# A change to a kernel

A Trainium2 kernel in raw Bass. Each change is traced through the code before it is run; then its result is given, and at the end why.

## The inputs

From the reference program:

~~~python
kernel_name = 'mk_conv_seq_d4_conv_nchw256_r4_bf6723'
~~~

The reference program's inputs, by name, type and shape:

~~~text
x: float32 [16, 64, 32, 32]
L0_conv_w_qkv: float32 [768, 64]
L0_conv_w_proj: float32 [64, 256]
L0_conv_b_proj: float32 [64]
L0_conv_g1: float32 [64]
L0_conv_beta1: float32 [64]
L0_conv_g2: float32 [64]
L0_conv_beta2: float32 [64]
L0_conv_w1: float32 [256, 64]
L0_conv_b1: float32 [256]
L0_conv_w2: float32 [64, 256]
L0_conv_b2: float32 [64]
L1_conv_w1: float32 [64, 64, 3, 3]
L1_conv_g1: float32 [64]
L1_conv_b1: float32 [64]
L1_conv_m1: float32 [64]
L1_conv_v1: float32 [64]
L1_conv_w2: float32 [64, 64, 3, 3]
L1_conv_g2: float32 [64]
L1_conv_b2: float32 [64]
L1_conv_m2: float32 [64]
L1_conv_v2: float32 [64]
L2_conv_weight: float32 [1, 64, 1, 1]
L2_conv_bias: float32 [1, 64, 1, 1]
L3_conv_ln_w: float32 [64]
L3_conv_ln_b: float32 [64]
L3_conv_W_in: float32 [256, 64]
L3_conv_conv_w: float32 [128, 4]
L3_conv_conv_b: float32 [128]
L3_conv_W_x: float32 [36, 128]
L3_conv_W_dt: float32 [128, 4]
L3_conv_b_dt: float32 [128]
L3_conv_A_log: float32 [128, 16]
L3_conv_Dp: float32 [128]
L3_conv_W_out: float32 [64, 128]
~~~

## The kernel

This version passes the check below. Parts that the changes do not touch are left out, as marked.

~~~python
from contextlib import ExitStack
import concourse.bass as bass
from concourse import mybir
ALU = mybir.AluOpType
ACT = mybir.ActivationFunctionType
F32 = mybir.dt.float32
BF16 = mybir.dt.bfloat16
AX_X = mybir.AxisListType.X
P = 128
NB, C, IMG = 16, 64, 32
S = IMG * IMG
HALF = S // 2
# ... lines 13 to 15 left out
HEADS, DH = 8, 32
INNER = HEADS * DH
GH = P // DH
GROUPS = HEADS // GH
SCALE = float(DH) ** -0.5
KB = S // P
FLIGHT = 4
def for_both_images(vector):
    return vector.rearrange("(a c o) -> a c o", a=1, o=1).broadcast_to([2, C, 1])
def layer_norm_phase(nc, sem, x_d, gain, shift, mean_m, out_d):
    with ExitStack() as ctx:
# ... lines 27 to 31 left out
        xn = sb("ln_xn", [P, FLIGHT, S])
# ... lines 33 to 46 left out
        def _(sp):
# ... lines 48 to 53 left out
            for n, v in enumerate((gain, shift)):
# ... lines 55 to 65 left out
                    for h in range(2):
                        m = nc.tensor.matmul(stats[u][:, h * HALF:(h + 1) * HALF], mm[:], x[:, u, h * HALF:(h + 1) * HALF],
                                             start=True, stop=True)
                    m.then_inc(mean_done, 1)
                for u in range(FLIGHT):
                    pe.wait_ge(sq_done, FLIGHT * i + u + 1)
                    for h in range(2):
                        m = nc.tensor.matmul(stats[u][:, h * HALF:(h + 1) * HALF], mm[:], sq[:, u, h * HALF:(h + 1) * HALF],
                                             start=True, stop=True)
                    m.then_inc(var_done, 1)
        @block.scalar
        def _(act):
            nc.scalar.preload_act_table_set("natural_log_exp_and_others")
            act.wait_ge(eps_set, 1)
            act.sem_inc(ln_done, FLIGHT)
            with act.Fori(0, ROUNDS) as i:
                for u in range(FLIGHT):
                    act.wait_ge(xc_done, FLIGHT * i + u + 1 + FLIGHT)
                    nc.scalar.activation(sq[:, u, :], xc[:, u, :], ACT.Square).then_inc(sq_done, 1)
                for u in range(FLIGHT):
                    act.wait_ge(var_done, FLIGHT * i + u + 1)
                    act.wait_ge(xhat_done, FLIGHT * i + u + 1)
                    nc.scalar.activation(rstd[:, u, :], stats[u][:], ACT.Ln, bias=eps[:]).then_inc(ln_done, 1)
                    act.wait_ge(ln_done, FLIGHT * i + u + 1 + FLIGHT)
                    nc.scalar.activation(rstd[:, u, :], rstd[:, u, :], ACT.Exp, scale=-0.5).then_inc(rstd_done, 1)
        @block.vector
        def _(dve):
            nc.vector.memset(eps[:], EPS).then_inc(eps_set, 1)
            dve.sem_inc(xc_done, FLIGHT)
            dve.sem_inc(xhat_done, FLIGHT)
            dve.wait_ge(consts_in, 3 * DMA)
            with dve.Fori(0, ROUNDS) as i:
                for u in range(FLIGHT):
                    dve.wait_ge(mean_done, FLIGHT * i + u + 1)
                    nc.vector.tensor_tensor(xc[:, u, :], x[:, u, :], stats[u][:], ALU.subtract).then_inc(xc_done, 1)
                for u in range(FLIGHT):
                    dve.wait_ge(rstd_done, FLIGHT * i + u + 1)
                    dve.wait_ge(xn_free, FLIGHT * i + u + 1)
                    nc.vector.tensor_tensor(xn[:, u, :], xc[:, u, :], rstd[:, u, :], ALU.mult).then_inc(xhat_done, 1)
                    dve.wait_ge(xhat_done, FLIGHT * i + u + 1 + FLIGHT)
                    nc.vector.tensor_scalar(xn[:, u, :], xn[:, u, :], gb[:, 0:1], gb[:, 1:2], ALU.mult, ALU.add).then_inc(xn_done, 1)
        @block.gpsimd
        def _(pool):
            pool.sem_inc(xn_free, FLIGHT)
            with pool.Fori(0, ROUNDS) as i:
                for u in range(FLIGHT):
                    pool.wait_ge(xn_done, FLIGHT * i + u + 1)
                    pool.dma_start(ov[bass.ds(FLIGHT * i + u, 1)].rearrange("a p s -> (a p) s"), xn[:, u, :])\
                        .then_inc(stored[u // 2], DMA)
                    if u % 2:
                        pool.wait_ge(stored[u // 2], 2 * (i + 1) * DMA)
                        pool.sem_inc(xn_free, 2)
# ... lines 118 to 128 stand in the diff
    def executed(stage, kind, which, s):
        ahead = kind in MADE_AHEAD or (kind == "turn" and which == 0) or (kind == "max" and s >= LATE)
        if stage == "lead":
            return ahead
        if stage == "last":
# ... lines 134 to 146 stand in the diff
    N_EXTRA = {stage: len(us) - N_MAX[stage] for stage, us in UNITS.items()}
    def stage_before(stage, grp):
        if stage == "first":
            return "lead"
        return "first" if isinstance(grp, int) and grp == 1 else "mid"
    def counted_before(n, grp):
        if isinstance(grp, int) and grp <= 0:
            return n["lead"] * (grp + 1)
        return n["lead"] + n["first"] + n["mid"] * (grp - 1)
    def unit_count(stage, grp, unit):
        is_max = unit[1] == "max"
        same = [u for u in UNITS[stage] if (u[1] == "max") == is_max]
        return counted_before(N_MAX if is_max else N_EXTRA, grp) + same.index(unit) + 1
    def unit_of(stage, kind, which, s=None):
        return next(u for u in UNITS[stage] if u[1:3] == (kind, which) and s in (None, u[0]))
    def same_bank_before(stage, grp, unit):
        at = UNITS[stage].index(unit)
        for u in reversed(UNITS[stage][:at]):
            if u[3] == unit[3]:
                return stage, grp, u
        if stage == "lead":
            return None
        was = stage_before(stage, grp)
        return was, grp - 1, [u for u in UNITS[was] if u[3] == unit[3]][-1]
    with ExitStack() as ctx:
        sb = lambda name, shape, dt=F32: ctx.enter_context(nc.sbuf_tensor(name, shape, dt))
        ps = lambda name, shape: ctx.enter_context(nc.psum_tensor(name, shape, F32))
        xn = sb("at_xn", [P, S])
        w = sb("at_w", [P, 3 * INNER])
        ident = sb("at_ident", [P, P], BF16)
        ones = sb("at_ones", [P, P])
        ones_bf = sb("at_ones_bf", [P, P], BF16)
        QT = sb("at_QT", [P, 2, S])
        KT = sb("at_KT", [P, 2, S])
        QH = sb("at_QH", [P, 2, S], BF16)
        KH = sb("at_KH", [P, 2, S], BF16)
        V = sb("at_V", [P, 2, KB, P])
        probs = sb("at_probs", [P, KB, GH, HALF])
        prob_sums = sb("at_prob_sums", [P, 2, GH, HALF])
        pmax = sb("at_pmax", [P, KB, GH, 2])
        negm = sb("at_negm", [P, KB, GH, DH], BF16)
        nrow = sb("at_nrow", [P, 2, HALF], BF16)
        lden = sb("at_lden", [P, HALF])
        rden = sb("at_rden", [P, HALF])
        raw = sb("at_raw", [P, 2, HALF])
        att = sb("at_att", [P, 2, HALF])
        sc = ps("at_sc", [P, GH, HALF])
        ring = ps("at_ring", [P, SLOTS, HALF])
        O = ps("at_O", [P, HALF])
        names = ("consts_in", "consts_set", "xn_in", "max_ready", "max_done", "extra_ready", "extra_done", "cast_done",
                 "negm_done", "sc_ready", "exp_done", "pv_done", "pool_sums", "lden_done", "rden_done", "od_free", "att_done")
        (consts_in, consts_set, xn_in, max_ready, max_done, extra_ready, extra_done, cast_done, negm_done, sc_ready,
         exp_done, pv_done, pool_sums, lden_done, rden_done, od_free, att_done) = (sem(f"at_{n}") for n in names)
        att_stored = [sem(f"at_att_stored{n}") for n in range(2)]
        block = ctx.enter_context(nc.Block())
        def hs(h):
            return slice(h * HALF, (h + 1) * HALF)
        def blk(k):
            return slice(k * P, (k + 1) * P)
        def head(h):
            return slice(h * DH, (h + 1) * DH)
        def first_groups(grp):
            return isinstance(grp, int) and grp <= 0
        def casts(grp, kind, which):
            return 4 * (grp + 1) + 2 * which + "qk".index(kind) + 1
        def image_loop(eng, period):
            period(0, 0, "first")
# ... lines 214 to 217 left out
            period(NG - 2, 0, "mid")
            period(NG - 1, 1, "last")
        @block.sync
        def _(sp):
            for rows in (slice(0, C), slice(C, P)):
                sp.dma_start(w[rows, :], wqkvT).then_inc(consts_in, DMA)
            sp.dma_start(ident[:], ident_bf).then_inc(consts_in, DMA)
            def load_x(b):
                for rows in (slice(0, C), slice(C, P)):
                    sp.dma_start(xn[rows, :], xn_d[bass.ds(b, 1)].rearrange("a c s -> (a c) s")).then_inc(xn_in, DMA)
            def store(b, g, half):
                sp.wait_ge(att_done, 2 * (GROUPS * b + g) + half + 1)
                sp.dma_start(attn_d[bass.ds(b, 1), g * P:(g + 1) * P, hs(half)].rearrange("a c s -> (a c) s"),
                             att[:, half, :]).then_inc(att_stored[half], DMA)
            def image(b, stage):
                if stage != "first":
                    store(b - 1, 1, 1)
                if stage != "last":
                    at = "first" if stage == "first" else "mid"
                    sp.wait_ge(extra_ready, unit_count(at, GROUPS * b, unit_of(at, "v", 1)))
                    load_x(b + 1)
                store(b, 0, 0)
                store(b, 0, 1)
                store(b, 1, 0)
            load_x(0)
            image(0, "first")
            with sp.Fori(0, NB // 2 - 1) as i:
                for n in range(2):
                    image(2 * i + 1 + n, "mid")
            image(NB - 1, "last")
            store(NB - 1, 1, 1)
            for half in range(2):
                sp.wait_ge(att_stored[half], NG * DMA)
        @block.tensor
        def _(pe):
            pe.wait_ge(consts_in, 3 * DMA)
            pe.wait_ge(consts_set, 3)
            def wait_for_bank(stage, grp, unit):
                before = same_bank_before(stage, grp, unit)
                if before:
                    pe.wait_ge(max_done if before[2][1] == "max" else extra_done, unit_count(*before))
                    if before[2][1] in "qk":
                        pe.wait_ge(cast_done, casts(before[1], *before[2][1:3]))
            def maxima(stage, grp, par, s, heads):
                later, quad = max_quad(s)
                if not executed(stage, "max", heads[0], s):
                    return
                p = par if later == 0 else 1 - par
                if quad == 0 and heads[0] == 0:
                    pe.wait_ge(cast_done, 4 * (grp + later) + 4)
                for h in heads:
                    unit = unit_of(stage, "max", h, s)
# ... lines 270 to 301 stand in the diff
                unit = unit_of(stage, "turn", half)
                wait_for_bank(stage, grp, unit)
                pe.wait_ge(negm_done, 2 * (grp + 1 - half) + half + 1)
                for k in range(KB // 2):
# ... lines 306 to 325 stand in the diff
                if kb == 0:
                    at = stage if half else stage_before(stage, grp)
                    pe.wait_ge(extra_done, unit_count(at, grp if half else grp - 1, unit_of(at, "turn", half)))
                for h in range(GH):
                    if h % 2 == 0 and not (stage == "first" and s == 0):
                        pe.wait_ge(exp_done, 2 * (STEPS * grp + s - 1) + h // 2 + 1)
                    nc.tensor.matmul(sc[:, h, :], KT[head(h), par, blk(kb)], QT[head(h), par, hs(half)], start=True, stop=False)
                for h in range(GH):
                    row = slice(h * DH, h * DH + 1)
                    m = nc.tensor.matmul(sc[:, h, :], ones_bf[row, :], nrow[row, half, :], start=False, stop=True)
                    if h % 2:
                        m.then_inc(sc_ready, 1)
            def values(grp, par, s):
                half, kb = divmod(s, KB)
                if kb == 0 and not (isinstance(grp, int) and grp == 0 and half == 0):
                    pe.wait_ge(od_free, 2 * grp + half)
                for h in range(GH):
                    m = nc.tensor.matmul(O[head(h), :], V[:, par, kb, head(h)], probs[:, kb, h, :],
                                         start=(kb == 0), stop=(kb == KB - 1))
                m.then_inc(pv_done, 1)
            def period(grp, par, stage):
# ... lines 347 to 369 stand in the diff
                    values(grp, par, STEPS - 1)
                    D = ring[:, 0, :]
                    pe.wait_ge(max_done, counted_before(N_MAX, grp) + N_MAX["last"])
                    pe.wait_ge(extra_done, counted_before(N_EXTRA, grp) + N_EXTRA["last"])
                    pe.wait_ge(pool_sums, SUMMED * 2 * NG)
                    srcs = [probs[:, k, :, :] for k in range(SUMMED + 1, KB)] + [prob_sums[:, 1, :, :]]
                    for n, src in enumerate(srcs):
                        for h in range(GH):
                            m = nc.tensor.matmul(D[head(h), :], ones[:, head(h)], src[:, h, :],
                                                 start=(n == 0), stop=(n == len(srcs) - 1))
                    m.then_inc(extra_ready, 1)
            pe.wait_ge(xn_in, 2 * DMA)
            period(-1, 1, "lead")
            image_loop(pe, period)
        @block.scalar
        def _(act):
            nc.scalar.preload_act_table_set("natural_log_exp_and_others")
            def take(stage, grp, unit, to, func=ACT.Copy):
                act.wait_ge(extra_ready, unit_count(stage, grp, unit))
                nc.scalar.activation(to, ring[:, unit[3], :], func).then_inc(extra_done, 1)
            def take_out(grp, half):
                act.wait_ge(pv_done, STEPS * grp + KB * (half + 1))
                if not (isinstance(grp, int) and grp == 0):
                    act.wait_ge(att_done, 2 * grp + half - 1)
                nc.scalar.activation(raw[:, half, :], O[:], ACT.Copy).then_inc(od_free, 1)
            def reciprocal(count):
                act.wait_ge(extra_done, count)
                nc.scalar.activation(rden[:], lden[:], ACT.Exp, scale=-1.0).then_inc(rden_done, 1)
            def period(grp, par, stage):
                for s in range(STEPS):
                    half, kb = divmod(s, KB)
                    if stage != "lead":
                        if not (stage == "first" and half == 0):
                            act.wait_ge(pv_done, STEPS * grp + s - KB + 1)
                            if kb <= SUMMED:
                                act.wait_ge(pool_sums, SUMMED * (2 * grp + half - 1) + max(kb, 1))
                        for pair in range(2):
                            act.wait_ge(sc_ready, 2 * (STEPS * grp + s) + pair + 1)
                            two = slice(2 * pair, 2 * pair + 2)
                            nc.scalar.activation(probs[:, kb, two, :].rearrange("p h q -> p (h q)"),
                                                 sc[:, two, :].rearrange("p h q -> p (h q)"), ACT.Exp,
# ... lines 411 to 418 stand in the diff
                        if kind in "qk":
                            take(stage, grp, unit, {"q": QT, "k": KT}[kind][:, 1 - par, hs(which)])
                        elif kind == "v":
                            if which == 0 and stage != "lead" and stage != "first":
                                act.wait_ge(pv_done, STEPS * grp)
                            take(stage, grp, unit, V[:, 1 - par, which::2, :])
                        elif kind == "turn":
                            take(stage, grp, unit, nrow[:, which, :])
                        else:
                            if not (stage == "first"):
                                act.wait_ge(rden_done, 2 * (grp - which) + which)
                            take(stage, grp, unit, lden[:], ACT.Ln)
                            if not (stage == "first"):
                                act.wait_ge(att_done, 2 * (grp - which) + which)
                            reciprocal(unit_count(stage, grp, unit))
                if stage == "last":
                    count = counted_before(N_EXTRA, grp) + N_EXTRA["last"] + 1
                    act.wait_ge(extra_ready, count)
                    act.wait_ge(rden_done, 2 * NG - 1)
                    nc.scalar.activation(lden[:], ring[:, 0, :], ACT.Ln).then_inc(extra_done, 1)
                    take_out(grp, 1)
                    act.wait_ge(att_done, 2 * NG - 1)
                    reciprocal(count)
            period(-1, 1, "lead")
            image_loop(act, period)
        @block.vector
        def _(dve):
            nc.vector.memset(ones[:], 1.0).then_inc(consts_set, 1)
            nc.vector.memset(ones_bf[:], 1.0).then_inc(consts_set, 1)
            nc.vector.memset(negm[:], 0.0).then_inc(consts_set, 1)
            dve.wait_ge(consts_set, 3)
            def reduce(stage, grp, s, heads):
                if not executed(stage, "max", heads[0], s):
                    return
                _, quad = max_quad(s)
                for h in heads:
                    unit = unit_of(stage, "max", h, s)
                    dve.wait_ge(max_ready, unit_count(stage, grp, unit))
                    nc.vector.tensor_reduce(pmax[:, quad // 2, h, quad % 2:quad % 2 + 1], ring[:, unit[3], :], AX_X, ALU.max,
                                            negate=True).then_inc(max_done, 1)
            def combine(stage, grp, s, half):
                if not executed(stage, "turn", half, s):
                    return
# ... lines 462 to 479 stand in the diff
                    if s == LATE + KB - 1:
                        combine(stage, grp, s, 0)
            period(-1, 1, "lead")
            image_loop(dve, period)
        @block.gpsimd
        def _(pool):
            def normalise(grp, half):
                pool.wait_ge(rden_done, 2 * grp + half + 1)
                pool.wait_ge(od_free, 2 * grp + half + 1)
                if not (isinstance(grp, int) and grp == 0):
                    pool.wait_ge(att_stored[half], grp * DMA)
                nc.gpsimd.tensor_tensor(att[:, half, :], rden[:], raw[:, half, :], ALU.mult).then_inc(att_done, 1)
# ... lines 492 to 504 stand in the diff
def feed_forward_conv_phase(nc, sem, attn_d, x_d, wpT, b_proj, g2, beta2, w1T, b1, w2T, b2, mean_m,
                            c1, bn1, c2, bn2, out_d, total):
    ROUNDS = PAIRS // 2
    FF = w1T.shape[1]
    M = FF // P
    PADDED = IMG + 2
    KH = 3
    with ExitStack() as ctx:
        sb = lambda name, shape, dt=F32: ctx.enter_context(nc.sbuf_tensor(name, shape, dt))
        mm = sb("fc_mm", [P, P])
        wp = sb("fc_wp", [P, GROUPS, C])
        w1 = sb("fc_w1", [P, 2, FF])
        w2 = sb("fc_w2", [P, M, C])
        cw = sb("fc_cw", [P, 2, 2 * KH, C])
        cols = sb("fc_cols", [P, 12])
        b1c = sb("fc_b1c", [P, M])
        bn = sb("fc_bn", [P, 8])
        eps = sb("fc_eps", [P, 1])
        acc = sb("fc_acc", [P, 2])
        att = sb("fc_att", [P, 2, 2, GROUPS, S])
        x = sb("fc_x", [P, 2, S])
        y = sb("fc_y", [P, 2, S])
        yc = sb("fc_yc", [P, 2, S])
        sq = sb("fc_sq", [P, 2, S])
        rstd = sb("fc_rstd", [P, 2, S])
        yn = sb("fc_yn", [P, 2, S])
        hid = sb("fc_hid", [P, 2, 2, M, S])
        y2 = sb("fc_y2", [P, 2, S])
        pad1 = sb("fc_pad1", [P, 2, 2, PADDED, PADDED])
        pad2 = sb("fc_pad2", [P, 2, 2, PADDED, PADDED])
        res = sb("fc_res", [P, 2, S])
        out = sb("fc_out", [P, 2, S])
        A = [ctx.enter_context(nc.psum_tensor(f"fc_A{u}", [P, S], F32)) for u in range(2)]
        B = [ctx.enter_context(nc.psum_tensor(f"fc_B{u}", [P, S], F32)) for u in range(2)]
        (cleared, eps_set, first_in, consts_in, vectors_in, bn_ln, bn_inv, bn_tmp, bn_done, proj_done, y_done, mean_done, yc_done, sq_done, var_done,
         ln_done, rstd_done, xhat_done, yn_done, ff1_done, relu_done, ff2_done, y2_done, pad1_first, pad1_second, conv1_done, c1_done, pad2_second,
         conv2_done, res_done, out_done, out_free, total_done) = (
            sem(f"fc_{n}") for n in ("cleared", "eps_set", "first_in", "consts_in", "vectors_in", "bn_ln", "bn_inv", "bn_tmp", "bn_done", "proj_done", "y_done",
                                     "mean_done", "yc_done", "sq_done", "var_done", "ln_done", "rstd_done", "xhat_done",
                                     "yn_done", "ff1_done", "relu_done", "ff2_done", "y2_done", "pad1_first", "pad1_second",
                                     "conv1_done", "c1_done", "pad2_second",
                                     "conv2_done", "res_done", "out_done", "out_free", "total_done"))
        in_sem = [sem(f"fc_in{u}") for u in range(2)]
        stored = [sem(f"fc_stored{u}") for u in range(2)]
        block = ctx.enter_context(nc.Block())
        xv = x_d.rearrange("(p b) c s -> p (b c) s", b=2)
        ov = out_d.rearrange("(p b) c s -> p (b c) s", b=2)
        av = attn_d.rearrange("(p b) (g q) s -> p b g q s", b=2, q=P)
        vectors = [b_proj, g2, beta2, b2, *bn1, *bn2]
        N_MATRICES, N_VECTORS = 1 + 2 + 2 * 3, M + len(vectors)
        def hs(h):
            return slice(h * HALF, (h + 1) * HALF)
        def first(t, u, b):
            return t[0:C, u, b, 1:1 + IMG, 1:1 + IMG]
        def second(t, u, b):
            return t[C:P, u, b, 1:1 + IMG, 0:IMG]
        def lines(h):
            return slice(h * IMG // 2, (h + 1) * IMG // 2)
        def rows(b):
            return slice(b * C, (b + 1) * C)
# ... lines 565 to 573 left out
        def _(sp):
# ... lines 575 to 585 left out
            for b in range(2):
                sp.dma_start(w1[rows(b), b, :], w1T).then_inc(consts_in, DMA)
            sp.dma_start(w2[:], w2T.rearrange("(m p) c -> p m c", p=P)).then_inc(consts_in, DMA)
            for n, c in enumerate((c1, c2)):
                taps = c.rearrange("i (y x) o -> i y x o", y=KH)
                for x_tap, to in enumerate((cw[0:C, n, 0:KH, :], cw[C:P, n, 0:KH, :], cw[0:C, n, KH:, :])):
                    sp.dma_start(to, taps[:, :, x_tap, :]).then_inc(consts_in, DMA)
# ... lines 593 to 597 left out
        def _(pe):
            pe.sem_inc(proj_done, 2)
            pe.wait_ge(first_in, 2 * DMA)
            def statistics(dst, src, u, done):
                for h in range(2):
                    m = nc.tensor.matmul(dst[u][:, hs(h)], mm[:], src[:, u, hs(h)], start=True, stop=True)
                m.then_inc(done, 1)
            def conv(dst, src, n, u, h):
                for t in range(2 * KH):
                    y0, x0 = h * IMG // 2 + t % KH, 2 * (t // KH)
                    for b in range(2):
                        m = nc.tensor.matmul(dst[u][rows(b), hs(h)], cw[:, n, t, :],
                                             src[:, u, b, y0:y0 + IMG // 2, x0:x0 + IMG],
                                             start=(t == 0), stop=(t == 2 * KH - 1))
                return m
            def project(i, u):
                pe.wait_ge(in_sem[u], (i + 1) * (2 * GROUPS + 1) * DMA)
                pe.wait_ge(c1_done, 4 * i + 2 * u + 2)
                for h in range(2):
                    for g in range(GROUPS):
                        for b in range(2):
                            m = nc.tensor.matmul(A[u][rows(b), hs(h)], wp[:, g, :], att[:, u, b, g, hs(h)],
                                                 start=(g == 0), stop=(g == GROUPS - 1))
                m.then_inc(proj_done, 1)
# ... lines 622 to 627 left out
            def hidden(i, u):
                pe.wait_ge(yn_done, 2 * i + u + 1)
                for t in range(2 * M):
# ... lines 631 to 633 left out
                    for h in range(2):
                        m = nc.tensor.matmul(dst[u][:, hs(h)], w1[:, t // M, (t % M) * P:(t % M + 1) * P], yn[:, u, hs(h)],
                                             start=True, stop=True)
                    m.then_inc(ff1_done, 1)
            def second_layer(i, u):
                pe.wait_ge(relu_done, (2 * i + u + 1) * 2 * M)
                for h in range(2):
                    for m in range(M):
                        for b in range(2):
                            k = nc.tensor.matmul(B[u][rows(b), hs(h)], w2[:, m, :], hid[:, u, b, m, hs(h)],
                                                 start=(m == 0), stop=(m == M - 1))
                k.then_inc(ff2_done, 1)
            def a_pass(back, front):
                i, u = back
                if front:
                    project(*front)
# ... lines 650 to 664 left out
            for stage in (project, means, variances):
# ... lines 666 to 672 left out
        def _(act):
# ... lines 674 to 694 left out
            def pad(i, u):
                act.wait_ge(y2_done, 2 * i + u + 1)
                for b in range(2):
                    m = nc.scalar.activation(first(pad1, u, b), img(y2[rows(b), u, :]), ACT.Copy)
                m.then_inc(pad1_first, 1)
            def relu_conv1(i, u, h):
                act.wait_ge(conv1_done, 4 * i + 2 * u + h + 1)
                for b in range(2):
                    m = nc.scalar.activation(first(pad2, u, b)[:, lines(h), :], img(A[u][rows(b), :])[:, lines(h), :],
                                             ACT.Relu, bias=bn[rows(b), 2:3], scale=bn[rows(b), 1:2])
# ... lines 705 to 724 left out
        def _(dve):
            dve.sem_inc(y_done, 2)
            nc.vector.memset(eps[:], EPS).then_inc(eps_set, 1)
            for b in range(2):
                nc.vector.memset(w1[rows(1 - b), b, :], 0.0).then_inc(cleared, 1)
            for n in range(2):
                nc.vector.memset(cw[C:P, n, KH:, :], 0.0).then_inc(cleared, 1)
# ... lines 732 to 755 left out
            def add_y(i, u):
# ... lines 757 to 760 left out
                for b in range(2):
                    m = nc.vector.tensor_copy(second(pad1, u, b), img(y2[rows(b), u, :]))
                m.then_inc(pad1_second, 1)
            def copy_conv1(i, u, h):
                dve.wait_ge(c1_done, 4 * i + 2 * u + h + 5)
                for b in range(2):
                    m = nc.vector.tensor_copy(second(pad2, u, b)[:, lines(h), :], first(pad2, u, b)[:, lines(h), :])
# ... lines 768 to 790 left out
        def _(pool):
            pool.sem_inc(out_free, 2)
            for n, v in enumerate(vectors):
# ... lines 794 to 938 left out
def whiten_norm_phase(nc, sem, x, wm, weight, bias, ln_w, ln_b, mean_m, xw_d, xn_d):
    ROUNDS = PAIRS // FLIGHT
    with ExitStack() as ctx:
# ... lines 942 to 946 left out
        xn = sb("wn_xn", [P, FLIGHT, S])
# ... lines 948 to 950 left out
        bank = [ctx.enter_context(nc.psum_tensor(f"wn_bank{u}", [P, S], F32)) for u in range(FLIGHT)]
# ... lines 952 to 960 left out
        def _(sp):
            for n, v in enumerate((weight, bias, ln_w, ln_b)):
                sp.dma_start(cols[:, n:n + 1], for_both_images(v)).then_inc(consts_in, DMA)
            sp.dma_start(mm[:], mean_m).then_inc(consts_in, DMA)
            for dst in (xw_d, xn_d):
                sp.dma_start(dst[NB], x[0:C, 0, :]).then_inc(filled, DMA)
            sp.wait_ge(filled, 2 * DMA)
        @block.tensor
        def _(pe):
            pe.wait_ge(consts_in, 5 * DMA)
            with pe.Fori(0, ROUNDS) as i:
                for n, (src, done) in enumerate(((x, white_done), (xw, mean_done), (sq, var_done))):
                    for u in range(FLIGHT):
                        if n == 0:
                            pe.wait_ge(ln_done, FLIGHT * i + u + 1)
                        elif n == 1:
# ... lines 977 to 980 left out
                        for h in range(2):
                            hs = slice(h * HALF, (h + 1) * HALF)
                            m = nc.tensor.matmul(bank[u][:, hs], (wm if n == 0 else mm)[:], moving[:, hs], start=True, stop=True)
# ... lines 984 to 999 left out
        def _(dve):
            nc.vector.memset(eps[:], EPS).then_inc(eps_set, 1)
            dve.wait_ge(consts_in, 5 * DMA)
            with dve.Fori(0, ROUNDS) as i:
# ... lines 1004 to 1011 left out
                for u in range(FLIGHT):
                    dve.wait_ge(rstd_done, FLIGHT * i + u + 1)
                    nc.vector.tensor_tensor(xn[:, u, :], xc[:, u, :], rstd[:, u, :], ALU.mult).then_inc(xhat_done, 1)
                    dve.wait_ge(xhat_done, FLIGHT * i + u + 1)
                    nc.vector.tensor_scalar(xn[:, u, :], xn[:, u, :], cols[:, 2:3], cols[:, 3:4], ALU.mult, ALU.add)\
                        .then_inc(xn_done, 1)
        @block.gpsimd
        def _(pool):
            pool.sem_inc(free, FLIGHT)
            with pool.Fori(0, ROUNDS) as i:
                for u in range(FLIGHT):
                    pool.wait_ge(xn_done, FLIGHT * i + u + 1)
                    for dst, src in ((xw_d, xw), (xn_d, xn)):
# ... lines 1025 to 1029 left out
def state_space_phase(nc, sem, xn_d, xw_d, w_inT, conv_w, conv_b, w_xT, w_dtT, b_dt, a_log, d_p, w_outT,
                      select_m, ident_m, out_d):
    DI, KC = conv_w.shape
    N = a_log.shape[1]
    R = w_dtT.shape[0]
# ... lines 1035 to 1037 left out
    with ExitStack() as ctx:
        sb = lambda name, shape, dt=F32: ctx.enter_context(nc.sbuf_tensor(name, shape, dt))
        ps = lambda name: ctx.enter_context(nc.psum_tensor(name, [P, S], F32))
# ... lines 1041 to 1046 left out
        w_out = sb("ss_w_out", [P, C])
        select = sb("ss_select", [3 * 2 * N, 2 * N, P], BF16)
        ident = sb("ss_ident", [P, P])
        xn = sb("ss_xn", [P, S])
        xw = sb("ss_xw", [C, 2, S])
# ... lines 1052 to 1069 left out
        res = sb("ss_res", [C, S])
# ... lines 1071 to 1080 left out
        def hs(h):
            return slice(h * HALF, (h + 1) * HALF)
# ... lines 1083 to 1090 left out
        def _(sp):
            def load(dst, src, b, done):
                sp.dma_start(dst, src[bass.ds(b, 1)].rearrange("a c s -> (a c) s")).then_inc(done, DMA)
            sp.dma_start(w_in[0:C, :], w_inT).then_inc(xn_in, DMA)
            load(xn[0:C, :], xn_d, 0, xn_in)
            sp.dma_start(cw[:], conv_w).then_inc(consts_in, DMA)
            for n, v in enumerate((conv_b, b_dt, d_p)):
# ... lines 1098 to 1108 left out
            def image(b, par):
                sp.wait_ge(gate_done, b + 1)
                load(xn[0:C, :], xn_d, b + 1, xn_in)
# ... lines 1112 to 1126 left out
        def _(pe):
            pe.wait_ge(cleared, 3)
            def unit(b, par, k):
                if k == 0:
# ... lines 1131 to 1134 left out
                    for h in range(2):
                        m = nc.tensor.matmul(aux[:, hs(h)], w_in[:, 0:DI], xn[:, hs(h)], start=True, stop=True)
                elif k == 1:
                    pe.wait_ge(xpad_done, b + 1)
                    for h in range(2):
                        m = nc.tensor.matmul(aux[:, hs(h)], w_in[:, DI:2 * DI], xn[:, hs(h)], start=True, stop=True)
                elif k == 2:
                    pe.wait_ge(gate_done, b + 1)
                    pe.wait_ge(u_done, b + 1)
                    for h in range(2):
                        m = nc.tensor.matmul(aux[0:2 * N + R, hs(h)], w_x[:], u_in[:, par, hs(h)], start=True, stop=True)
                else:
                    pe.wait_ge(dt_done, b + 1)
                    pe.wait_ge(rest_done, b + 1)
                    rows = slice(2 * N, 2 * N + R)
                    for h in range(2):
                        m = nc.tensor.matmul(aux[:, hs(h)], w_dt[rows, :], dt[rows, hs(h)], start=True, stop=True)
                m.then_inc(aux_ready, 1)
            pe.sem_inc(y_ready, DEPTH)
            def spread(dst, first, b, par, n):
                for h in range(2):
                    m = nc.tensor.matmul(dst[:, hs(h)], select[:, first + n, :], bc[0:3 * 2 * N, par, hs(h)],
# ... lines 1157 to 1163 left out
            def add_state(b, par, n):
# ... lines 1165 to 1167 left out
                for h in range(2):
                    m = nc.tensor.matmul(Y[:, hs(h)], ident[:], seen[:, n % DEPTH, hs(h)], start=(n == 0), stop=(n == N - 1))
                m.then_inc(y_ready, 1)
            def step(b, par, n):
# ... lines 1172 to 1174 left out
                for at, k in ((AT_X, 0), (AT_Z, 1), (AT_BC, 2), (AT_DT, 3)):
                    if n == at:
# ... lines 1177 to 1188 left out
            with pe.Fori(0, NB // 2) as j:
                for g in range(2):
                    b = 2 * j + g
                    before = (b, g, TURN - 1)
                    for now in loop_steps(b, g):
# ... lines 1194 to 1196 left out
                        if now[2] == 1:
                            pe.wait_ge(y_step, 2 * b + 3)
                            pe.wait_ge(lin_done, b + 2)
                            for h in range(2):
                                m = nc.tensor.matmul(aux[0:C, hs(h)], w_out[:], yv[1][:, hs(h)], start=True, stop=True)
# ... lines 1202 to 1275 left out
        def _(dve):
            nc.vector.memset(w_in[C:P, :], 0.0).then_inc(cleared, 1)
            nc.vector.memset(xn[C:P, :], 0.0).then_inc(cleared, 1)
# ... lines 1279 to 1328 left out
            def finish(b, par, n):
# ... lines 1330 to 1335 left out
                if n == 2:
# ... lines 1337 to 1339 left out
                    nc.vector.tensor_tensor(res[:], xw[:, par, :], aux[0:C, :], ALU.add).then_inc(res_done, 1)
# ... lines 1341 to 1393 left out
def conv_transformer_ssm(nc, a, out):
    with ExitStack() as ctx:
        def sem(name):
            return ctx.enter_context(nc.semaphore(name))
        def scratch(name, shape):
            return nc.dram_tensor(name, shape, F32, kind="Internal").ap()
        xn_d = scratch("scratch_xn", [NB, C, S])
        attn_d = scratch("scratch_attn", [NB, INNER, S])
        x2_d = scratch("scratch_x2", [NB, C, S])
        xw_d = scratch("scratch_xw", [NB + 1, C, S])
        xm_d = scratch("scratch_xm", [NB + 1, C, S])
# ... lines 1405 to 1420 left out
def kernel(**inputs):
# ... lines 1422 to 1429 left out
    for name in ("L1_conv_w1", "L1_conv_w2"):
        arrays[name] = arrays[name].transpose(1, 2, 3, 0).reshape(C, 9, C)
    for name in ("L2_conv_weight", "L2_conv_bias"):
        arrays[name] = arrays[name].reshape(C)
# ... lines 1434 to 1436 left out
    arrays["mean_m"] = np.kron(np.eye(2), np.full((C, C), 1.0 / C)).astype(np.float32)
    arrays["pair_m"] = np.kron(np.ones((2, 2)), np.eye(C)).astype(np.float32)
# ... lines 1439 to 1442 left out
    for name, v in arrays.items():
        v = np.ascontiguousarray(v)
        sent[f"in_{name}"] = v
        args[name] = nc.dram_tensor(f"in_{name}", v.shape, mybir.dt.from_np(v.dtype), kind="ExternalInput").ap()
    out = nc.dram_tensor("out", (NB, C, IMG, IMG), F32, kind="ExternalOutput").ap()
# ... lines 1448 to 1450 left out
~~~

## The check

Each version is built for the chip and then run in the instruction-level simulator with its race detector on. The run must end, and the outputs must be finite and agree with the reference within bounds. A version can fail by a data race, a semaphore race, a deadlock, NaN or inf, wrong values, a read of memory that it has not written, or a refusal by the build. The simulator fills memory that was never written with NaN and refuses most reads of bytes that still belong to an earlier tile.

## Change 1, to the kernel above

~~~diff
--- before.py
+++ after.py
@@ -118,11 +118,12 @@
 def attention_phase(nc, sem, xn_d, wqkvT, ident_bf, attn_d):
     NG = NB * GROUPS
     STEPS = 2 * KB
-    LATE = 3
+    LATE = 5
     SUMMED = 4
     SLOTS = 3
-    extra = {0: [("q", 0), ("k", 0)], 1: [("q", 1), ("k", 1), ("den", 1)], 4: [("turn", 1)], 6: [("v", 0), ("v", 1)],
-             9: [("den", 0)], 12: [("turn", 0)]}
+    extra = {0: [("q", 0)], 1: [("k", 0)], 2: [("q", 1)], 3: [("k", 1)], 5: [("den", 1)], 6: [("turn", 1)],
+             7: [("v", 0)], 8: [("v", 1)], 13: [("den", 0)], 14: [("turn", 0)]}
+    den_terms = {4: (1, (0, 1)), 5: (1, (2, 3)), 10: (0, (0,)), 11: (0, (1,)), 12: (0, (2,)), 13: (0, (3,))}
     MADE_AHEAD = ("q", "k", "v")
     def max_quad(s):
         return (0, STEPS - LATE + s) if s < LATE else (1, s - LATE)
@@ -134,13 +135,11 @@
             return not ahead
         return not (stage == "first" and kind == "den" and which == 1)
     def period_units(stage):
-        found, at = [], 0
+        found = []
         for s in range(STEPS):
-            plan = [("max", h) for h in (0, 1)] + extra.get(s, []) + [("max", h) for h in (2, 3)]
-            for kind, which in plan:
-                if executed(stage, kind, which, s):
-                    found.append((s, kind, which, at % SLOTS))
-                at += 1
+            plan = [("max", h) for h in range(GH)] + extra.get(s, [])
+            found += [(s, kind, which, which % 2 if kind == "max" else 2) for kind, which in plan
+                      if executed(stage, kind, which, s)]
         return found
     UNITS = {stage: period_units(stage) for stage in ("lead", "first", "mid", "last")}
     N_MAX = {stage: sum(u[1] == "max" for u in us) for stage, us in UNITS.items()}
@@ -270,32 +269,29 @@
                     wait_for_bank(stage, grp, unit)
                     nc.tensor.matmul(ring[:, unit[3], :], QH[head(h), p, blk(quad // 2)], KH[head(h), p, hs(quad % 2)],
                                      start=True, stop=True).then_inc(max_ready, 1)
-            def project(stage, grp, par, half):
-                if not executed(stage, "q", half, 0):
+            def project(stage, grp, par, kind, half):
+                if not executed(stage, kind, half, 0):
                     return
-                if half == 0 and par == 1:
+                if kind == "q" and half == 0 and par == 1:
                     pe.wait_ge(xn_in, (grp + 3) * DMA)
-                units = [unit_of(stage, kind, half) for kind in "qk"]
-                for n, unit in enumerate(units):
-                    wait_for_bank(stage, grp, unit)
+                unit = unit_of(stage, kind, half)
+                wait_for_bank(stage, grp, unit)
+                n = "qk".index(kind)
+                rows = slice(n * C, (n + 1) * C)
+                at = n * INNER + (1 - par) * P
+                nc.tensor.matmul(ring[:, unit[3], :], w[rows, at:at + P], xn[rows, hs(half)],
+                                 start=True, stop=True).then_inc(extra_ready, 1)
+            def values_projected(stage, grp, par, n):
+                if not executed(stage, "v", n, 0):
+                    return
+                unit = unit_of(stage, "v", n)
+                wait_for_bank(stage, grp, unit)
+                at = 2 * INNER + (1 - par) * P
+                for j in range(KB // 2):
                     rows = slice(n * C, (n + 1) * C)
-                    at = n * INNER + (1 - par) * P
-                    nc.tensor.matmul(ring[:, unit[3], :], w[rows, at:at + P], xn[rows, hs(half)],
-                                     start=True, stop=True).then_inc(extra_ready, 1)
-            def values_projected(stage, grp, par):
-                if not executed(stage, "v", 0, 6):
-                    return
-                units = [unit_of(stage, "v", n) for n in range(2)]
-                for unit in units:
-                    wait_for_bank(stage, grp, unit)
-                at = 2 * INNER + (1 - par) * P
-                for k in range(KB):
-                    n = k % 2
-                    rows = slice(n * C, (n + 1) * C)
-                    m = nc.tensor.matmul(ring[:, units[n][3], blk(k // 2)], xn[rows, blk(k)], w[rows, at:at + P],
+                    m = nc.tensor.matmul(ring[:, unit[3], blk(j)], xn[rows, blk(2 * j + n)], w[rows, at:at + P],
                                          start=True, stop=True)
-                    if k >= KB - 2:
-                        m.then_inc(extra_ready, 1)
+                m.then_inc(extra_ready, 1)
             def turn(stage, grp, half):
                 if not executed(stage, "turn", half, 0):
                     return
@@ -306,20 +302,20 @@
                     m = nc.tensor.matmul(ring[:, unit[3], blk(k)], negm[:, half * KB // 2 + k, :, :].rearrange("p h d -> p (h d)"),
                                          ident[:], start=True, stop=True)
                 m.then_inc(extra_ready, 1)
-            def denominators(stage, grp, half, part):
+            def denominators(stage, grp, half, terms):
                 if not executed(stage, "den", half, 0):
                     return
                 unit = unit_of(stage, "den", half)
-                if part == 0:
-                    wait_for_bank(stage, grp, unit)
-                else:
-                    pe.wait_ge(pool_sums, SUMMED * (2 * (grp - half) + half + 1))
                 srcs = [probs[:, k, :, :] for k in range(SUMMED + 1, KB)] + [prob_sums[:, half, :, :]]
-                for n in (2 * part, 2 * part + 1):
+                for n in terms:
+                    if n == 0:
+                        wait_for_bank(stage, grp, unit)
+                    if n == len(srcs) - 1:
+                        pe.wait_ge(pool_sums, SUMMED * (2 * (grp - half) + half + 1))
                     for h in range(GH):
                         m = nc.tensor.matmul(ring[head(h), unit[3], :], ones[:, head(h)], srcs[n][:, h, :],
                                              start=(n == 0), stop=(n == len(srcs) - 1))
-                if part:
+                if len(srcs) - 1 in terms:
                     m.then_inc(extra_ready, 1)
             def scores(stage, grp, par, s):
                 half, kb = divmod(s, KB)
@@ -347,23 +343,21 @@
                 for s in range(STEPS):
                     if stage != "lead":
                         scores(stage, grp, par, s)
-                    if s % KB == 2 and stage != "lead":
-                        denominators(stage, grp, 1 - s // KB, 1)
                     maxima(stage, grp, par, s, (0, 1))
-                    if s < 2:
-                        project(stage, grp, par, s)
-                    if s % KB == 1 and stage != "lead":
-                        denominators(stage, grp, 1 - s // KB, 0)
-                    if s == 4 or s == 12:
-                        turn(stage, grp, 1 if s == 4 else 0)
-                    if s == 6:
-                        values_projected(stage, grp, par)
+                    for kind, which in extra.get(s, []):
+                        if kind in "qk":
+                            project(stage, grp, par, kind, which)
+                        elif kind == "v":
+                            values_projected(stage, grp, par, which)
+                        elif kind == "turn":
+                            turn(stage, grp, which)
                     if stage != "lead":
-                        if s == 0:
-                            if stage != "first":
-                                values(grp - 1, 1 - par, STEPS - 1)
-                        else:
+                        if s in den_terms:
+                            denominators(stage, grp, *den_terms[s])
+                        if s:
                             values(grp, par, s - 1)
+                        elif stage != "first":
+                            values(grp - 1, 1 - par, STEPS - 1)
                     maxima(stage, grp, par, s, (2, 3))
                 if stage == "last":
                     pe.wait_ge(exp_done, 2 * STEPS * NG)
@@ -411,8 +405,7 @@
                                                  scale=SCALE).then_inc(exp_done, 1)
                     if kb == 0 and stage not in ("lead", "first") or stage == "first" and s == KB:
                         take_out(grp - 1 + half, 1 - half)
-                    todo = [u for u in extra.get(s, []) if u[0] != "den"]
-                    for kind, which in todo + [u for u in extra.get(s - 1, []) if u[0] == "den"]:
+                    for kind, which in extra.get(s, []):
                         if not executed(stage, kind, which, s):
                             continue
                         unit = unit_of(stage, kind, which)
@@ -462,18 +455,19 @@
                 dve.wait_ge(max_done, unit_count(stage, grp, unit_of(stage, "max", 3, s)))
                 four = slice(half * KB // 2, (half + 1) * KB // 2)
                 nc.vector.tensor_reduce(negm[:, four, :, 0], pmax[:, four, :, :], AX_X, ALU.min).then_inc(negm_done, 1)
-            def cast(stage, grp, par, which):
-                if not executed(stage, "q", which, which):
+            def cast(stage, grp, par, kind, which):
+                if not executed(stage, kind, which, which):
                     return
-                for kind, to in (("q", QH), ("k", KH)):
-                    unit = unit_of(stage, kind, which)
-                    dve.wait_ge(extra_done, unit_count(stage, grp, unit))
-                    nc.vector.tensor_copy(to[:, 1 - par, hs(which)], ring[:, unit[3], :]).then_inc(cast_done, 1)
+                unit = unit_of(stage, kind, which)
+                dve.wait_ge(extra_done, unit_count(stage, grp, unit))
+                to = QH if kind == "q" else KH
+                nc.vector.tensor_copy(to[:, 1 - par, hs(which)], ring[:, unit[3], :]).then_inc(cast_done, 1)
             def period(grp, par, stage):
                 for s in range(STEPS):
+                    for kind, which in extra.get(s - 1, []):
+                        if kind in "qk":
+                            cast(stage, grp, par, kind, which)
                     reduce(stage, grp, s, (0, 1))
-                    if s < 2:
-                        cast(stage, grp, par, s)
                     reduce(stage, grp, s, (2, 3))
                     if s == LATE - 1:
                         combine(stage, grp, s, 1)
@@ -492,13 +486,13 @@
             def period(grp, par, stage):
                 for half in range(2):
                     for k in range(1, SUMMED + 1):
-                        if k == SUMMED - 1 and not (stage == "first" and half == 0):
-                            normalise(grp - 1 + half, 1 - half)
                         pool.wait_ge(exp_done, 2 * (STEPS * grp + KB * half + k) + 2)
                         if k > 1:
                             pool.wait_ge(pool_sums, SUMMED * (2 * grp + half) + k - 1)
                         before = probs[:, 0, :, :] if k == 1 else prob_sums[:, half, :, :]
                         nc.gpsimd.tensor_tensor(prob_sums[:, half, :, :], before, probs[:, k, :, :], ALU.add).then_inc(pool_sums, 1)
+                    if not (stage == "first" and half == 0):
+                        normalise(grp - 1 + half, 1 - half)
                 if stage == "last":
                     normalise(grp, 1)
             image_loop(pool, period)
~~~

### Trace

**Step 1, the diff in order.**
- Constants: `LATE` 3 to 5; `extra` re-timed so q0, k0, q1, k1, den1, turn1, v0, v1, den0, turn0 stand at s = 0, 1, 2, 3, 5, 6, 7, 8, 13, 14; `den_terms` is new.
- `period_units`: max units use ring bank `which % 2`; every extra uses bank 2. Counts behind max_* and extra_* change.
- `project`, `values_projected`: one unit per call, bank 2, extra_ready.
- `denominators`: terms listed by step, reading probs and prob_sums; waits on pool_sums.
- PE `period`: new order of calls.
- ACT: den is taken in its own step instead of the next.
- DVE: `cast` per kind, one step after its projection, before the reduces (QH, KH, cast_done).
- Pool: `normalise` moves after all four adds (att, rden, raw, att_stored).

**Step 2, unit order against issue order.** A count only means something if PE, ACT and DVE treat units in list order. Extras are listed by s, one per step. PE raises extra_ready per project, v and turn at that step. For den it does so `if len(srcs) - 1 in terms`; srcs has 3 + 1 = 4 entries, so index 3, at s=5 for den1 and s=13 for den0, which are exactly the listed steps. ACT loops over `extra.get(s, [])`, the same sequence. Max units are heads 0 to 3 per step, with PE and DVE both doing (0,1) then (2,3). Max and extra are counted separately, so an extra between the two pairs is harmless. Stage "first" drops den1 in both the list and `denominators`; "last" keeps max s<5, den1, turn1, den0. Orders agree.

**Step 3, bank 2 reuse.** Could PE overwrite bank 2 before ACT or DVE has read it? Lead: q0 has no predecessor. k0 at s=1 finds q0 and waits for extra_done and `casts(-1,"q",0)` = 1. q1 waits for cast 2, k1 for cast 3. DVE casts q0, k0, q1, k1 at s=1..4, giving 1..4 in that order. Mid: q0 waits for turn0 of the former period; den1's first term at s=4 waits for k1's extra_done and cast 4; turn1 waits for den1, v0 for turn1, v1 for v0, den0 for v1 at s=10, turn0 for den0. In "last", den1 finds the mid turn0 and den0 finds turn1. Each has its wait.

**Step 4, an accumulation group left open.** den1 spans s=4 and 5, den0 s=10 to 13. Does another write clear the bits in bank 2? `extra` holds nothing at 4 or 9 to 12, turn1 comes at 6 and turn0 at 14; at 5 and 13 den is the only entry, and maxima write only banks 0 and 1. The Trainium skill's PSUM page limits a first-matmul clear to the bank and quadrants written, so the four head quadrants keep their sums.

**Step 5, maxima banks.** Heads 0 and 2 share bank 0 from different row tiles. `wait_for_bank` before head 2 waits on max_done of head 0 of that step, and head 0 of the next step waits on head 2. First trip of "first": predecessor is lead's s=15, head 2. So they never overlap, and q (rows 0–63) against k (rows 64–127) is separated by step 3's waits.

**Step 6, LATE = 5.** Quads 11..15 run at s=0..4 from `par`, quads 0..10 at s=5..15 from `1 - par`. PE's s=5 wait is cast_done 4(grp+1)+4, met by the k1 cast at DVE s=4. Casts write QH/KH `[1 - par]`, whose last PE reads were at s<5 one period earlier, whose max_ready values DVE has already passed. `combine` half 1 at s=4 sees quads 8..15 complete, half 0 at s=12 sees 0..7; turns at 6 and 14 wait on negm_done 2grp+2 and 2grp+3. Lead gives 1. Correct.

**Step 7, does den read probs before ACT overwrites it?** den1 of the former group reads kb 5, 6 at s=4 and kb 7 plus sums at s=5. ACT overwrites 5, 6, 7 at s=5, 6, 7 after sc_ready of that same step, and those score matmuls follow the den terms on PE, where the TensorE page says matmuls complete in program order. den0 reads 5, 6, 7 at s=10, 11, 12; overwrites come at 13, 14, 15. Availability: scores at s=10 wait for exp_done of step 9. prob_sums: half 0 is rewritten after exp of next step 1, half 1 after step 9, both behind the den reads at s=13 and s=5 through sc_ready. The last term waits pool_sums 8grp (den1) or 8grp+4 (den0), exact.

**Step 8, can the later normalise deadlock?** Mid period: pool does half-0 adds (exp steps 1–4), then `normalise(grp-1, 1)` needing rden_done 2grp, made by ACT at s=5. ACT there needs att_done 2grp−1, from `normalise(grp-1, 0)` ending the former pool period, whose rden 2grp−1 came at ACT s=13. ACT s=8..12 need pool_sums 8grp+1..4, all before the normalise. ACT s=13 needs att_done 2grp, just reached after s=5. take_out at s=0 needs 2grp−2 and at s=8 2grp−1, both met. att_stored needs stores of the preceding group; SP's v1 wait (s=8) stands before only later stores. No cycle.

**Step 9, PE/ACT/DVE cycle at s=0, 1.** ACT s=0 in take_out waits for values(grp−1,15), which PE issues after q0 without needing q0's take. ACT then takes q0, DVE casts it after reducing s=0, whose matmuls are issued, and PE's k0 proceeds. ACT s=5 waits for den1, issued by PE without needing anything beyond ACT's s=4 and the casts. It closes.

**Step 10, values and loads.** `blk(2 * j + n)` for j=0..3 fills the four blocks that `V[:, 1 - par, which::2, :]` expects. The pv_done wait stands on v0, and v1 follows on ACT. v1 is the last xn reader, and SP waits for its extra_ready before `load_x`. q0 is first and carries the xn_in wait, (grp+3)·DMA; k0 follows it on PE.

**Step 11, the tail.** D in bank 0 waits for all max_done and extra_done; rden 63, att_done 63, then rden 64 for `normalise(31, 1)`. All reachable. The image_loop's hidden middle periods are unchanged.

**Step 12, forecast.** No fault was found. The riskiest access is den1's late read of probs kb 5 and 6 at s=4, closed by ACT's `sc_ready` wait at s=5 and PE's ordered completion. The version is expected to pass.

Verdict before the run: it passes the check (chance of passing: 91 in 100).

### Result

The version passed the check. It also gave the right result on a Trainium2 chip.

## Why change 1 passed

A near version failed with a data race:

~~~text
PsumBankConflict: PSUM bank conflict (core 0): PE WRITE(at_ring) and the earlier PE WRITE(at_ring) both use PSUM bank 6, partitions 0-31, and nothing orders them: the earlier instruction is PE instruction #47 and engine PE is only synchronized with PE instructions through #44. PSUM collision: two Tensor Engine matmuls from different row tiles (stationary operands at SBUF partitions 0 and 64, tiling mode 64x128) write the same PSUM bank quadrant (partitions 0-127 and 0-127) without ordering. The PE array runs different row tiles of one tiling mode concurrently; on trn2 this is NRT error 1004 (PSUM_COLLISION) at 4 or more fp32 columns per matmul and silently wrong sums at 1-2 columns.
[cut]
~~~

From that version to this one:

~~~diff
--- before.py
+++ after.py
@@ -289,5 +289,5 @@
                 at = 2 * INNER + (1 - par) * P
                 for j in range(KB // 2):
-                    rows = slice(j % 2 * C, (j % 2 + 1) * C)
+                    rows = slice(n * C, (n + 1) * C)
                     m = nc.tensor.matmul(ring[:, unit[3], blk(j)], xn[rows, blk(2 * j + n)], w[rows, at:at + P],
                                          start=True, stop=True)
~~~

One easy place to break was the rewritten value projection. Its four matmuls write four blocks of one bank, `ring[:, unit[3], blk(j)]`, with no wait between them. `rows = slice(n * C, (n + 1) * C)` keeps all four on one row tile: rows 0–63 for v0, 64–127 for v1. Changing tile between v0 and v1 costs `wait_for_bank`, which waits for v0's `extra_done`.

The near version differs only in `slice(j % 2 * C, (j % 2 + 1) * C)`, so neighbouring j alternate between stationary operands at partitions 0 and 64. The message reports exactly those two starts, in `at_ring` bank 6. That is likely ring slot 2, after the four banks of `sc`; the pair is likely two neighbouring j of one v unit, since the message names no line.

The rule is in the message and in the Trainium skill's PSUM page: TensorE writes from different row tiles of one tiling mode must not use one bank quadrant at once, and software must order them. In-order completion does not exempt them. Disjoint columns give no protection.

The earlier kernel alternated rows too, but `n = k % 2` chose row tile and bank together. No chip run of the near version is shown; its matmuls have 128 columns, above the message's 4.

The trace in hindsight. The forecast was right, but the trace did not test the deciding risk. Step 5 applied the row-tile rule to the maxima and to q against k, and step 3 ordered v0 before v1. Step 10 checked only that the blocks match `V[:, 1 - par, which::2, :]` and never asked which rows the four unordered matmuls of one unit use.

Step 9 is false in "without needing anything beyond ACT's s=4 and the casts": den1's last term also waits for `pool_sums` 8grp, as step 7 says, and the maxima before it wait for `max_done`. The last four of those 8grp adds belong to the former group and precede `normalise(grp - 1, 0)` there, so no cycle follows.

Step 1 is false in saying that the counts behind extra_* change: the ten extras keep their order (q0, k0, q1, k1, den1, turn1, v0, v1, den0, turn0), so only the max_* counts change. Nothing later in the trace rests on it.

The passing run agrees with steps 8 and 11 on no deadlock.

To carry over. When a change gathers matmuls of one tiling mode that used separate PSUM banks into one bank quadrant, check that those without a wait or an explicit drain between them take their operands from the same row tile, even if they write disjoint columns.
